# A change to a kernel

A Trainium2 kernel in raw Bass. Each change is traced through the code before it is run; then its result is given, and at the end why.

## The inputs

From the reference program:

~~~python
kernel_name = 'mk_vit_tower_cls_d2_tok_img512_r4_6244b1'
~~~

The reference program's inputs, by name, type and shape:

~~~text
x: float32 [32, 3, 64, 64]
cls_tok: float32 [1, 1, 128]
L0_tok_W: float32 [128, 768]
L0_tok_b: float32 [128]
L0_attn_wq: complex64 [8, 16, 16]
L0_attn_wk: complex64 [8, 16, 16]
L0_attn_wv: complex64 [8, 16, 16]
L0_attn_w1: complex64 [128, 128]
L0_attn_w2: complex64 [128, 128]
L0_attn_gn_scale: float32 [128]
L0_attn_gn_bias: float32 [128]
L0_ffn_gate_w: float32 [8, 128]
L0_ffn_gate_b: float32 [8]
L0_ffn_sw1: float32 [2, 512, 128]
L0_ffn_sb1: float32 [2, 512]
L0_ffn_sw2: float32 [2, 128, 512]
L0_ffn_sb2: float32 [2, 128]
L0_ffn_rw1: float32 [8, 512, 128]
L0_ffn_rb1: float32 [8, 512]
L0_ffn_rw2: float32 [8, 128, 512]
L0_ffn_rb2: float32 [8, 128]
L1_attn_w_qkv: float32 [128, 1536]
L1_attn_b_qkv: float32 [1536]
L1_attn_th1: float32 [8, 8]
L1_attn_th2: float32 [8, 8]
L1_attn_w_out: float32 [512, 128]
L1_attn_b_out: float32 [128]
L1_ffn_Wg: float32 [128, 32]
L1_ffn_W1: float32 [32, 128, 128]
L1_ffn_b1: float32 [32, 128]
L1_ffn_W2: float32 [32, 128, 128]
L1_ffn_b2: float32 [32, 128]
~~~

## The kernel

This version passes the check below. Parts that the changes do not touch are left out, as marked.

~~~python
from contextlib import ExitStack
import numpy as np
import concourse.bass as bass
from concourse import mybir
F32 = mybir.dt.float32
I32 = mybir.dt.int32
U32 = mybir.dt.uint32
F32R = mybir.dt.float32r
BF16 = mybir.dt.bfloat16
ALU = mybir.AluOpType
ACT = mybir.ActivationFunctionType
AX = mybir.AxisListType
B, S, D = 32, 17, 128
T = B * S
IMGS = 7
GT = IMGS * S
G = -(-T // GT)
KC = 6
H, E16 = 8, 16
EA, FF, FC = 10, 512, 4
NS = 2
ER = EA - NS
BS = 128
# ... lines 24 to 27 left out
ROOMS = 64 * BS
# ... lines 29 to 31 left out
WRING = 8
# ... lines 33 to 35 left out
SHARED_BANKS = (6, 7, 2, 3, 6)
# ... lines 37 to 39 left out
GRPS = 8
PER = B // GRPS
Q = 32
TP = T + Q - S
# ... lines 44 to 50 stand in the diff
PAIRS = EM // 2
ROOM = 64
RS = 44
TAKEN = 48
WHOLE = 112
WHOLE_LAST = 64
REC = 16
HALF_STEP = 16384
# ... lines 59 to 68 stand in the diff
SPLIT = 2 * GT
TURN_BANK = (5, 0, 4, 0)
FILL_BANK = (0, None, None, None)
VG_BANKS = (5, 6, 7, 5, 6)
EPS = 1e-5
def rows(g):
    return min(GT, T - g * GT)
def cols(g):
    return slice(g * GT, g * GT + rows(g))
def build(nc, dram, out):
    with ExitStack() as ctx:
        def sb(name, shape, dt=F32):
            return ctx.enter_context(nc.sbuf_tensor(name, shape, dt))
        def sb_in(scope, name, shape, dt=F32):
            return scope.enter_context(nc.sbuf_tensor(name, shape, dt))
        def sem(name):
            return ctx.enter_context(nc.semaphore(name))
        ps = ctx.enter_context(nc.psum_tensor("ps", [128, 8, 512], F32))
        ident = sb("ident", [128, 128])
# ... lines 88 to 106 left out
        filler = sb("filler", [128, 512], BF16)
# ... lines 108 to 113 left out
        b_out = sb("b_out", [GT, D])
        router_w = sb("router_w", [128, EM])
        before = sb("before", [GT, GT], BF16)
# ... lines 117 to 120 left out
        row_kept = sb("row_kept", [128, 1])
        rec = sb("rec", [GT, G, 2, REC])
        rec_in = sb("rec_in", [128, PAIRS, REC])
        slot_w = sb("slot_w", [128, PAIRS])
# ... lines 125 to 127 left out
        bn = sb("bn", [GT, G, 6])
        mv = sb("mv", [GT, G, 2])
        ln_rstd = sb("ln_rstd", [GT, G])
        top8 = sb("top8", [GT, G, 8])
# ... lines 132 to 148 left out
        pair_w = sb("pair_w", [GT, G, 2])
        marks2 = sb("marks2", [GT, G, 2, EM], BF16)
        place_of = sb("place_of", [GT, 2, EM])
# ... lines 152 to 159 stand in the diff
        sm_max = sb("sm_max", [128, GRPS, H])
        sm_sum = sb("sm_sum", [128, GRPS, H])
        probs = sb("probs", [128, GRPS, H, Q])
# ... lines 163 to 166 left out
        m1 = sb("m1", [128, EM, D])
        m2 = sb("m2", [128, EM, D])
        moe_b2 = sb("moe_b2", [128, PAIRS, D])
        slot_pos = sb("slot_pos", [GT, EM, RS])
        token_no = sb("token_no", [128, T])
        x_hi = sb("x_hi", [GT, G, D], F32R)
        x_lo = sb("x_lo", [GT, G, D], F32R)
# ... lines 174 to 202 left out
        with ExitStack() as hidden0:
# ... lines 204 to 212 left out
            w_f = sb_in(hidden0, "w_f", [128, H, D])
        with ExitStack() as attention1:
            keysT = sb_in(attention1, "keysT", [128, H, T])
            heldT = sb_in(attention1, "heldT", [128, H, T])
            xq = sb_in(attention1, "xq", [128, GRPS, D])
            sm_e = sb_in(attention1, "sm_e", [128, GRPS, H, S])
            probsT = sb_in(attention1, "probsT", [128, GRPS, H, Q])
            in_slot = sb_in(attention1, "in_slot", [GT, 2, EM, RS], F32R)
# ... lines 221 to 226 stand in the diff
        yT = sb("yT", [128, T])
        small = ["patch_w", "embed_ind", "embed_rows", "ident", "w_proj", "w_vg", "w_ret_out",
                 "gn_scale", "gn_bias", "parity", "decay", "centre_w", "gate_w", "gate_b", "iota", "b1_cols", "b2_all", "sb2_all", "route_c", "room_base", "pair_ids", "spare_row",
                 "w_t", "th1_q", "th2_v", "w_out", "b_out", "router_w", "before", "ones", "moe_b1",
                 "m1", "m2", "slot_base", "row_kept", "rec", "slot_pos", "token_no"]
        together = (("m1", "m2"), ("w_ret_out", "centre_w", "gate_w", "gate_b", "iota", "route_c", "b1_cols", "sb2_all", "pair_ids", "spare_row"),
# ... lines 233 to 253 left out
        stats_ready = sem("stats_ready")
# ... lines 255 to 284 left out
        picks_ready = sem("picks_ready")
# ... lines 286 to 321 left out
        wf_out = sem("wf_out")
        x_stored = sem("x_stored")
        xq_loaded = sem("xq_loaded")
# ... lines 325 to 327 left out
        dots_read = sem("dots_read")
# ... lines 329 to 332 left out
        held_out = sem("held_out")
        proj1_done = sem("proj1_done")
        h_joined = sem("h_joined")
        pool_set = sem("pool_set")
# ... lines 337 to 344 stand in the diff
        in_slot_ready = sem("in_slot_ready")
        gathered = sem("gathered")
        x2T_ends = sem("x2T_ends")
        x2T_mid = sem("x2T_mid")
        scattered2 = sem("scattered2")
        rec_loaded = sem("rec_loaded")
        slot_w_ready = sem("slot_w_ready")
        up2_done = sem("up2_done")
        hid2_ready = sem("hid2_ready")
        down2_done = sem("down2_done")
# ... lines 355 to 360 stand in the diff
        h_settled = sem("h_settled")
        low_out = sem("low_out")
        high_out = sem("high_out")
# ... lines 364 to 380 left out
        def load_rest(eng, tile, rest_sem):
            eng.dma_start(tile[WHOLE:GT, 0:LAST, :, :].rearrange("p g k d -> p g (k d)"),
                          pair_rows()[0:LAST * GT].rearrange("(g p) c -> p g c", p=GT)[WHOLE:GT]).then_inc(rest_sem, 16)
            eng.dma_start(tile[WHOLE_LAST:rows(LAST), LAST, :, :].rearrange("p k d -> p (k d)"),
                          pair_rows()[LAST * GT + WHOLE_LAST:T]).then_inc(rest_sem, 16)
# ... lines 386 to 389 left out
        def here(eng, *names):
            for n in names:
                eng.wait_ge(loaded[n], landed[n])
# ... lines 393 to 395 left out
        def _(sp):
            def load(name, dst, src):
                sp.dma_start(dst, src).then_inc(loaded[name], 16)
# ... lines 399 to 417 left out
            for half in range(2):
                at = (1 + half) * HALF_STEP
# ... lines 420 to 439 left out
            for b in range(ER, NB):
                at = sp.value_load(room_at[0:1, b - ER:b - ER + 1], min_val=0, max_val=ROOMS - BS)
# ... lines 442 to 464 left out
            for half in range(2):
                at = (1 + half) * HALF_STEP
# ... lines 467 to 472 left out
        def _(pool):
# ... lines 474 to 506 left out
            def gates(g):
                n = rows(g)
                pool.wait_ge(silu_ready, g + 1)
                nc.gpsimd.tensor_tensor(gate_s[0:n, g, :], gate[0:n, g, :], gn_scale[0:n, :],
                                        ALU.mult).then_inc(gates_ready, 1)
                nc.gpsimd.tensor_tensor(gate_o[0:n, g, :], gate[0:n, g, :], gn_bias[0:n, :],
                                        ALU.mult).then_inc(gates_ready, 1)
# ... lines 514 to 533 left out
            nc.gpsimd.tensor_scalar(before16[:], before[:], 16.0, None, ALU.mult).then_inc(pool_set, 1)
            nc.gpsimd.tensor_scalar(ones16[:], ones[:], 16.0, None, ALU.mult).then_inc(pool_set, 1)
            here(pool, "pair_ids")
            nc.gpsimd.tensor_copy(xm[:, :, :, D:D + 1].bitcast(I32).rearrange("p g k a -> p (g k) a"),
                                  pair_ids[:].unsqueeze(2)).then_inc(ids_ready, 1)
# ... lines 539 to 545 left out
            def low_part(g):
                n = rows(g)
                pool.wait_ge(hi_ready, g + 1)
                nc.gpsimd.tensor_tensor(x_lo[0:n, g, :], xm[0:n, g, 0, 0:D], x_hi[0:n, g, :].bitcast(F32),
                                        ALU.subtract).then_inc(lo_ready, 1)
            def scatter2(g):
                n = rows(g)
                pool.wait_ge(slot_ready, g + 1)
                pool.wait_ge(weight_ready, g + 1)
                for k in range(2):
# ... lines 556 to 578 stand in the diff
                for g in groups:
                    act.wait_ge(xn_turned, layer * G + g + 1)
                    nc.scalar.copy(xT[:, cols(g)], ps[:, TURN_BANK[layer] + g % 2, 0:rows(g)]).then_inc(xT_ready, 1)
            here(act, "w_proj")
            nc.scalar.mul(w_neg[:], w_proj[:, 3, :], -1.0).then_inc(proj_negated, 1)
            act.wait_ge(score_done, 2)
            nc.scalar.copy(w_score[:, 0, :], ps[:, 7, 0:128]).then_inc(score_out, 1)
# ... lines 586 to 588 left out
            nc.scalar.copy(halves(qT0[:, 0, :]), ps[:, 0:2, 0:HALF]).then_inc(proj_out, 1)
            def values_out0(g):
                n = rows(g)
                act.wait_ge(vg_done, g + 1)
                nc.scalar.copy(vg[0:n, g, :], ps[0:n, VG_BANKS[g], 0:2 * D + E16]).then_inc(vg_out, 1)
# ... lines 594 to 602 left out
            def squares(g):
                n = rows(g)
                act.wait_ge(yc_done, g + 1)
                nc.scalar.activation(sq[0:n, g % 2, :, 0:E16], ps[0:n, 5, 0:D].rearrange("p (h e) -> p h e", h=H), ACT.Square,
                                     scale=E16 ** -0.5).then_inc(sq_ready, 1)
# ... lines 608 to 612 left out
            def z_out(g):
                act.wait_ge(z_turned, g + 1)
                nc.scalar.copy(zT[:, cols(g)], ps[:, 6, 0:rows(g)]).then_inc(zT_ready, 1)
            def deviation(g, nth=1):
                act.wait_ge(aggr_ready, nth * G + g + 1)
                nc.scalar.activation(ln_std[:, g:g + 1], mv[:, g, 1:2], ACT.Sqrt, bias=eps_col[:, 0:1]).then_inc(std_ready, 1)
            def second_copy(g, nth=1):
                act.wait_ge(xn_ready, nth * G + g + 1)
                act.wait_ge(ids_ready, 1)
                nc.scalar.copy(xm[0:rows(g), g, 1, 0:D], xm[0:rows(g), g, 0, 0:D]).then_inc(xm_ready, 1)
# ... lines 623 to 673 left out
            for b in range(NB):
# ... lines 675 to 677 left out
                for c in range(FC):
                    nc.scalar.activation(hid_b[:, b % RING, c, :], ps[:, b % 2, c * BS:(c + 1) * BS], ACT.Gelu,
                                         bias=w_ring[:, b % WRING, FF + c:FF + c + 1]).then_inc(block_hid, 1)
            act.wait_ge(top_shifted, 1)
            nc.scalar.activation(top_e[:], top_e[:], ACT.Exp).then_inc(top_exp, 1)
            def mixed_out(half):
                act.wait_ge(m_done, half + 1)
                nc.scalar.mul(m_x[:, 4 * half:4 * half + 4, :].rearrange("p g d -> p (g d)"), ps[:, half, :],
                              DH ** -0.5).then_inc(m_out, 1)
            def folded_out(half):
                act.wait_ge(wf_done, half + 1)
                nc.scalar.copy(w_f[:, 4 * half:4 * half + 4, :].rearrange("p g d -> p (g d)"),
                               ps[:, 2 + half, :]).then_inc(wf_out, 1)
            def keys_to(half, g):
                act.wait_ge(keys_done, H * half + g + 1)
                nc.scalar.copy(keysT[:, g, half * HALF:(half + 1) * HALF],
                               ps[:, A_BANKS[g % len(A_BANKS)], 0:HALF]).then_inc(keys_out, 1)
            def exponents(b):
                act.wait_ge(dots_read, b + 1)
                own = sm_e[:, BATCH * b:BATCH * b + BATCH]
                nc.scalar.activation(own, own, ACT.Exp).then_inc(sme_ready, 1)
            def held_to(grp):
                at = (grp % BATCH) * H * S
                act.wait_ge(held_done, grp // BATCH + 1)
                nc.scalar.copy(heldT[:, :, PER * S * grp:PER * S * (grp + 1)].rearrange("p h (i q) -> p i h q", i=PER),
                               ps[:, 4:4 + PER, at:at + H * S].rearrange("p i (h q) -> p i h q", h=H)
                               ).then_inc(held_out, 1)
# ... lines 705 to 715 left out
            exponents(0)
            keys_to(1, 6)
# ... lines 718 to 730 stand in the diff
                nc.scalar.copy(x_hi[0:n, g, :], xm[0:n, g, 0, 0:D]).then_inc(hi_ready, 1)
            def router_out(g):
                act.wait_ge(xn_turned, 3 * G + g + 1)
# ... lines 734 to 778 stand in the diff
            act.dma_start(out[:, SPLIT:T], yT[:, SPLIT:T]).then_inc(stored, 16)
        @blk.vector
        def _(dve):
            steps = [0]
            def step(ins):
                steps[0] += 1
                ins.then_inc(dve_step, 1)
                dve.wait_ge(dve_step, steps[0])
            def stats(nth, g):
                dve.wait_ge(h_joined, nth * G + g + 1)
                nc.vector.bn_stats(bn[:, g, :], h[:, g, :]).then_inc(stats_ready, 1)
            def aggregate(nth, g):
                dve.wait_ge(stats_ready, nth * G + g + 1)
                nc.vector.bn_aggr(mv[:, g, :], bn[:, g, :]).then_inc(aggr_ready, 1)
            def variance(nth, g):
                dve.wait_ge(aggr_ready, nth * G + g + 1)
                nc.vector.tensor_scalar(ln_var[:, g:g + 1], mv[:, g, 1:2], EPS, None,
                                        ALU.add).then_inc(var_ready, 1)
            def normalise(nth, g):
                width = D if nth == 0 else D - 1
                dve.wait_ge(rstd_ready, max(nth - 1, 0) * G + g + 1)
                nc.vector.tensor_scalar(xn[:, g, 0:width], h[:, g, 0:width], mv[:, g, 0:1], ln_rstd[:, g:g + 1],
                                        ALU.subtract, ALU.mult).then_inc(xn_ready, 1)
            def layernorm(nth, join):
                for t in range(G + 4):
                    if t < G:
                        join(t).then_inc(h_joined, 1)
# ... lines 806 to 808 left out
            nc.vector.memset(filler[:], 1.0).then_inc(filler_ready, 1)
# ... lines 810 to 816 left out
            for s_ in range(2):
                nc.vector.tensor_scalar(kT[:, s_, :], xT[:, 0:T], parity[:, s_:s_ + 1], None, ALU.mult).then_inc(x_masked, 1)
# ... lines 819 to 878 left out
            def place(g, count):
                n = rows(g)
                dve.wait_ge(room_done, g + count)
                at = ps[0:n, 4, 0:count * ER].rearrange("p (g e) -> p g e", e=ER).unsqueeze(2).to_broadcast([n, count, 2, ER])
# ... lines 883 to 967 left out
            def block_biased(b):
                if b < ER:
                    bias = b2_all[:, b, :]
                else:
                    own = dve.value_load(block_of[0:1, b - ER:b - ER + 1], min_val=0, max_val=ER - 1)
                    bias = b2_all[:, bass.ds(own, 1), :].rearrange("p a d -> p (a d)")
# ... lines 974 to 1013 left out
            def experts_joined(g):
# ... lines 1015 to 1018 left out
                nc.vector.scalar_tensor_tensor(h[0:n, g, :], o_tok[0:n, g, 0, :], pair_w[0:n, g, 0:1], h[0:n, g, :],
                                               ALU.mult, ALU.add).then_inc(first_added, 1)
            def pair_joined(g):
                n = rows(g)
                dve.wait_ge(first_added, g + 1)
                nc.vector.scalar_tensor_tensor(h[0:n, g, :], o_tok[0:n, g, 1, :], pair_w[0:n, g, 1:2],
                                               h[0:n, g, :], ALU.mult, ALU.add).then_inc(h_joined, 1)
# ... lines 1026 to 1044 left out
            def shifted(b):
# ... lines 1046 to 1050 left out
                nc.vector.tensor_tensor(sm_e[:, own], dots, sm_max[:, own].unsqueeze(3).to_broadcast(shape),
                                        ALU.subtract).then_inc(dots_read, 1)
            def softmaxed(b):
# ... lines 1054 to 1056 left out
                step(nc.vector.tensor_reduce(sm_sum[:, own], sm_e[:, own], AX.X, ALU.add))
                step(nc.vector.reciprocal(sm_sum[:, own], sm_sum[:, own]))
                nc.vector.tensor_tensor(probs[:, own, :, 0:S], sm_e[:, own], sm_sum[:, own].unsqueeze(3).to_broadcast(shape),
                                        ALU.mult).then_inc(probs_ready, 1)
# ... lines 1061 to 1075 stand in the diff
                n = rows(g)
                dve.wait_ge(logits_done, G + g + 1)
                own = ps[0:n, ROUTER_BANK[g], GT:GT + EM]
                step(nc.vector.max(top8[0:n, g, :], own))
                nc.vector.max_index(top_i[0:n, g, :], top8[0:n, g, :], own).then_inc(picks_ready, 1)
            def mark2(g):
                n = rows(g)
                shape = [n, 2, EM]
                dve.wait_ge(picks_ready, G + g + 1)
                nc.vector.tensor_tensor(marks2[0:n, g], iota[0:n].unsqueeze(1).to_broadcast(shape),
                                        top_i[0:n, g, 0:2].unsqueeze(2).to_broadcast(shape),
                                        ALU.is_equal).then_inc(pick_marked, 1)
            def place2(g):
# ... lines 1089 to 1093 left out
                nc.vector.tensor_tensor(picked_at[0:n, g, :], place_of[0:n, 0, :], place_of[0:n, 1, :],
                                        ALU.add).then_inc(at_ready, 1)
                with nc.allow_low_precision(reason="whole numbers below 2**24"):
                    nc.vector.tensor_reduce(slot[0:n, g, :], place_of[0:n], AX.X, ALU.add).then_inc(slot_ready, 1)
            def slots_marked(g):
                n = rows(g)
                if g == 0:
                    here(dve, "slot_pos", "token_no")
# ... lines 1102 to 1121 stand in the diff
            softmaxed(1)
            shifted(2)
            shifted(3)
# ... lines 1125 to 1193 stand in the diff
                                               h[0:n, g, :], ALU.mult, ALU.add).then_inc(h_settled, 1)
            dve.wait_ge(moe_b2_loaded, 32)
            def pair_biased(j):
# ... lines 1197 to 1220 stand in the diff
        def _(pe):
            def mm(out_, lhsT, rhs, first=True, last=True):
                return nc.tensor.matmul(out_, lhsT, rhs, start=first, stop=last)
            def turn(ready, base, src, turned, evacuated, after=False, bank=5, banks=2, groups=range(G), between=None,
                     fill_bank=None):
                for g in groups:
# ... lines 1227 to 1230 left out
                    nc.tensor.transpose(ps[0:src.shape[2], bank + g % banks, 0:n], src[0:n, g, :],
                                        ident[0:n, 0:n]).then_inc(turned, 1)
                    if between is not None and g >= 1:
                        between(g - 1)
                    if fill_bank is not None and g < G - 1:
                        fill(2, fill_bank)
            def turn_tokens(layer, groups=range(G), between=None):
                turn(xn_ready, [layer * G + g + 1 for g in range(G)], xn, xn_turned, (xT_ready, layer * G),
                     bank=TURN_BANK[layer], banks=2, groups=groups, between=between, fill_bank=FILL_BANK[layer])
            def fill(count, bank):
                for _ in range(count):
                    mm(ps[:, bank, :], filler[:, 0:128], filler[:])
            pe.wait_ge(filler_ready, 1)
            fill(6, 7)
            here(pe, "patch_w")
            for c in range(KC - 1):
                pe.wait_ge(patches_loaded[c], 16)
                for g in range(G):
                    mm(ps[0:rows(g), g, 0:D], patchesT[:, c, cols(g)], patch_w[:, c, :], c == 0, False)
            here(pe, "embed_ind", "embed_rows")
# ... lines 1251 to 1270 left out
            def values_gates(g):
                if g >= 3:
                    pe.wait_ge(silu_ready, g - 2)
                mm(ps[0:rows(g), VG_BANKS[g], 0:3 * D], xT[:, cols(g)], w_vg[:]).then_inc(vg_done, 1)
            def scores(g):
                n = rows(g)
                for r in range(4):
# ... lines 1278 to 1280 left out
                    for j in range(2):
                        dst = ps[0:n, r, 0:4 * GT].rearrange("p (j a n) -> p j a n", j=2, a=2)[:, j, :, 0:n]
                        last = mm(dst, kT[own, j, cols(g)], qT0[own, :, cols(g)])
                    last.then_inc(s_done, 1)
            def retain(g):
# ... lines 1286 to 1290 left out
                for j in range(2):
                    for a in range(2):
                        for r in range(4):
                            at = a * D + (2 * r + j) * E16
# ... lines 1295 to 1334 left out
            def first_logits(g):
                if g >= 2:
                    pe.wait_ge(picks_ready, g - 1)
                dst = ps[0:rows(g), 2 + g % 2, 0:ER]
# ... lines 1339 to 1341 left out
            def rooms_of(g, count):
# ... lines 1343 to 1347 left out
                for own in range(g, g + count):
                    dst = ps[0:n, 4, (own - g) * ER:(own - g + 1) * ER]
# ... lines 1350 to 1413 left out
            def shared_down(g):
                n = rows(g)
                dst = ps[0:n, SHARED_BANKS[g], 0:D]
# ... lines 1417 to 1483 left out
            def turn_second(g):
                turn(xn_ready, [2 * G + f + 1 for f in range(G)], xn, xn_turned, (xT_ready, 2 * G),
                     bank=TURN_BANK[2], groups=(g,))
            def keys(half, g):
                nth = H * half + g
                if nth == 2:
                    pe.wait_ge(m_out, 2)
                if nth >= len(A_BANKS):
                    pe.wait_ge(keys_out, nth + 1 - len(A_BANKS))
# ... lines 1493 to 1498 stand in the diff
                        last = mm(ps[Q * i:Q * i + Q, DOTS_BANK[b], s_ * H * S:(s_ + 1) * H * S].rearrange(
                            "p (h m) -> p h m", h=H), xT[:, at:at + Q], keysT[:, :, at:at + S])
                last.then_inc(dots_done, 1)
            def held(b):
                pe.wait_ge(probsT_ready, b + 1)
                if b >= 1:
                    pe.wait_ge(held_out, BATCH * b)
                for s_ in range(BATCH):
                    grp = BATCH * b + s_
                    for i in range(PER):
                        last = mm(ps[:, 4 + i, s_ * H * S:(s_ + 1) * H * S].rearrange("p (h q) -> p h q", h=H),
                                  xq[Q * i:Q * i + Q, grp, :], probsT[Q * i:Q * i + Q, grp, :, 0:S])
                last.then_inc(held_done, 1)
            def project(g):
                n = rows(g)
# ... lines 1514 to 1535 stand in the diff
                dst = ps[0:n, ROUTER_BANK[g], GT + EM:GT + 2 * EM]
                pe.wait_ge(picks_ready, G + g + 1)
                mm(dst, ones[0:2, 0:n], slot_base[:], True, False)
# ... lines 1539 to 1542 left out
                for k in range(2):
                    last = mm(dst, before16[0:n, 0:n], marks2[0:n, g, k, :], False, k == 1)
                last.then_inc(rank2_done, 1)
            def gather(g):
                n = rows(g)
                pe.wait_ge(hi_ready, g + 1)
# ... lines 1549 to 1565 stand in the diff
                shared_down(g)
            mixed(1)
# ... lines 1568 to 1584 left out
            pe.wait_ge(keys_out, 2 * H - 2)
            folded(0)
# ... lines 1587 to 1603 stand in the diff
            router_turn(1)
# ... lines 1605 to 1622 stand in the diff
            here(pe, "m1", "m2")
            def pair_up(j):
                if j == 0:
                    pe.wait_ge(x2T_ends, 1)
                elif 2 * j + 1 == BANK_OF_EXPERTS:
                    pe.wait_ge(x2T_mid, 1)
                elif 2 * j == 2 * BANK_OF_EXPERTS:
                    pe.wait_ge(x2T_ends, 2)
# ... lines 1631 to 1638 stand in the diff
                if j >= 2:
                    pe.wait_ge(o2_ready, j - 1)
                for half in range(2):
                    last = mm(ps[ROOM * half:ROOM * (half + 1), DOWN_BANK[j % 2], 0:D], hid2[:, 2 * j + half, :], m2[:, 2 * j + half, :])
                last.then_inc(down2_done, 1)
            def pair_summed(j):
                pe.wait_ge(of_token_ready, j + 1)
                pe.wait_ge(o2_hi_ready, j + 1)
                for i, own in enumerate((slice(0, SPLIT), slice(SPLIT, T))):
                    for part in (o2_hi, o2_lo):
# ... lines 1649 to 1655 stand in the diff
                if j < PAIRS - 1:
                    last.then_inc(summed, 1)
            def residual(g):
                n = rows(g)
# ... lines 1660 to 1679 stand in the diff
    x = i["x"].reshape(B, 3, 4, 16, 4, 16).transpose(1, 3, 5, 0, 2, 4).reshape(3 * 256, B, 16)
    xp = np.zeros((3 * 256, B, S), f)
# ... lines 1682 to 1688 left out
    def parts(w):
# ... lines 1690 to 1693 left out
    for hh in range(H):
# ... lines 1695 to 1707 left out
    at = np.arange(GT)
# ... lines 1709 to 1726 left out
    slots = np.arange(EM)[:, None]
    a["slot_base"] = np.stack([HALF_STEP * (1 + np.arange(EM) % 2), np.arange(EM) // 2]).astype(f)
    at_rank = np.arange(RS)[None, :]
    a["slot_pos"] = np.where(at_rank < CAP, HALF_STEP * (1 + slots % 2) + slots // 2 + REC * at_rank, -1).astype(f).reshape(-1)
    a["token_no"] = np.arange(T, dtype=f)
# ... lines 1732 to 1737 stand in the diff
    a["w2_s"] = i["L0_ffn_sw2"].reshape(NS, D, FC, 128).transpose(3, 0, 2, 1)
    a["b1_cols"] = i["L0_ffn_sb1"].reshape(NS * FC, 128).T
# ... lines 1740 to 1770 left out
~~~

## The check

Each version is built for the chip and then run in the instruction-level simulator with its race detector on. The run must end, and the outputs must be finite and agree with the reference within bounds. A version can fail by a data race, a semaphore race, a deadlock, NaN or inf, wrong values, a read of memory that it has not written, or a refusal by the build. The simulator fills memory that was never written with NaN and refuses most reads of bytes that still belong to an earlier tile.

## Change 1, to the kernel above

~~~diff
--- before.py
+++ after.py
@@ -44,7 +44,7 @@
 BATCH = 2
 BATCHES = GRPS // BATCH
 A_BANKS = (2, 3, 6, 7)
-DOTS_BANK = (0, 1, 4, 5)
+DOTS_BANK = (0, 1, 0, 1)
 OUT_BANK = (0, 3)
 EM = 32
 CAP = int(np.ceil(1.25 * 2 * T / EM))
@@ -59,10 +59,12 @@
 BANK_OF_EXPERTS = 11
 GATHER_BANKS = (5, 6, 7)
 CRING = 3
-AHEAD = 6
-LATE = 4
+AHEAD = 9
+EARLY_HI = 2
 LAST = G - 1
-ROUTER_BANK = (1, 2, 4, 1, 2)
+ROUTER_BANK = (1, 2, 1, 2, 1)
+BANK_EXPERTS = ((0, 11), (11, 22), (22, EM))
+WIN = 4
 UP_BANK = (0, 1)
 DOWN_BANK = (2, 5)
 SUM_BANK = (3, 4)
@@ -152,8 +154,8 @@
         picked_at = sb("picked_at", [GT, G, EM])
         slot = sb("slot", [GT, G, 2], U32)
         slot_in = sb("slot_in", [GT, G, 2], U32)
-        gap = sb("gap", [GT, G])
-        gap_sum = sb("gap_sum", [GT, G])
+        pair_sum = sb("pair_sum", [GT, G])
+        slot_sum = sb("slot_sum", [128, PAIRS])
         carried_w = sb("carried_w", [GT, G, 2])
         carried = sb("carried", [GT, G])
         fallback = sb("fallback", [GT, G])
@@ -221,6 +223,7 @@
             of_token = sb_in(attention1, "of_token", [128, CRING, T], F32R)
             o2_hi = sb_in(attention1, "o2_hi", [128, PAIRS, D], F32R)
             o2_lo = sb_in(attention1, "o2_lo", [128, PAIRS, D], F32R)
+            o2_w = sb_in(attention1, "o2_w", [128, WIN, D])
         x2T = sb("x2T", [128, EM, RS])
         hid2 = sb("hid2", [128, EM, ROOM])
         o2_sb = sb("o2_sb", [128, PAIRS, D])
@@ -337,8 +340,6 @@
         rank2_done = sem("rank2_done")
         slot_ready = sem("slot_ready")
         at_ready = sem("at_ready")
-        gap_ready = sem("gap_ready")
-        gap_exp = sem("gap_exp")
         weight_ready = sem("weight_ready")
         hi_ready = sem("hi_ready")
         lo_ready = sem("lo_ready")
@@ -355,6 +356,7 @@
         moe_b2_loaded = sem("moe_b2_loaded")
         o2_ready = sem("o2_ready")
         o2_hi_ready = sem("o2_hi_ready")
+        o2_scaled = sem("o2_scaled")
         o2_lo_ready = sem("o2_lo_ready")
         of_token_ready = sem("of_token_ready")
         summed = sem("summed")
@@ -556,23 +558,29 @@
                     nc.gpsimd.indirect_dma_start(
                         rec_rows[:], bass.IndirectOffsetOnAxis(ap=slot[0:n, g, k:k + 1], axis=0),
                         rec[0:n, g, k, :], None).then_inc(scattered2, 16)
+            def result_low(j):
+                pool.wait_ge(o2_hi_ready, j + 1)
+                nc.gpsimd.tensor_tensor(o2_lo[:, j, :], o2_w[:, j % WIN, :], o2_hi[:, j, :].bitcast(F32),
+                                        ALU.subtract).then_inc(o2_lo_ready, 1)
             pool.wait_ge(dots_done, BATCHES)
             nc.gpsimd.memset(hid2[:], 0.0).then_inc(pool_set, 1)
             here(pool, "row_kept", "rec")
             rstd(3, (0, 1))
             low_part(0)
             rstd(3, (2,))
+            low_part(1)
             scatter2(0)
-            low_part(1)
             rstd(3, (3,))
+            low_part(2)
             scatter2(1)
-            low_part(2)
             rstd(3, (4,))
+            low_part(3)
             scatter2(2)
-            low_part(3)
             low_part(4)
             scatter2(3)
             scatter2(4)
+            for j in range(PAIRS):
+                result_low(j)
         @blk.scalar
         def _(act):
             def turn_out(layer, groups=range(G)):
@@ -718,13 +726,17 @@
             keys_to(1, 7)
             exponents(1)
             folded_out(0)
+            exponents(2)
+            exponents(3)
             held_to(0)
             held_to(1)
-            exponents(2)
-            exponents(3)
             folded_out(1)
-            for grp in range(2, GRPS):
-                held_to(grp)
+            held_to(2)
+            held_to(3)
+            def attended(g):
+                n = rows(g)
+                act.wait_ge(stats_ready, 3 * G + g + 1)
+                nc.scalar.copy(h[0:n, g, :], ps[0:n, OUT_BANK[g % 2], 0:D]).then_inc(h_joined, 1)
             def high_part(g):
                 n = rows(g)
                 act.wait_ge(xn_ready, 3 * G + g + 1)
@@ -734,45 +746,68 @@
                 nc.scalar.copy(xT[:, cols(g)], ps[:, ROUTER_BANK[g], 0:rows(g)]).then_inc(xT_ready, 1)
             def gap_exponent(g):
                 n = rows(g)
-                act.wait_ge(gap_ready, g + 1)
-                nc.scalar.activation(gap[0:n, g:g + 1], gap[0:n, g:g + 1], ACT.Exp).then_inc(gap_exp, 1)
+                act.wait_ge(picks_ready, G + g + 1)
+                parts = rec[0:n, g].rearrange("p k c -> p (k c)")[:, 2:REC + 2:REC - 1]
+                nc.scalar.activation(parts, top8[0:n, g, 0:1].to_broadcast([n, 2]), ACT.Exp, bias=top8[0:n, g, 1:2],
+                                     scale=-1.0).then_inc(weight_ready, 1)
+            attended(0)
+            held_to(4)
+            held_to(5)
+            router_out(0)
+            attended(1)
+            held_to(6)
+            held_to(7)
             high_part(0)
-            router_out(0)
+            gap_exponent(0)
+            attended(2)
+            router_out(1)
             high_part(1)
-            gap_exponent(0)
-            router_out(1)
+            gap_exponent(1)
+            attended(3)
+            router_out(2)
             high_part(2)
-            gap_exponent(1)
-            router_out(2)
-            high_part(3)
             gap_exponent(2)
             router_out(3)
-            high_part(4)
+            attended(4)
+            high_part(3)
             gap_exponent(3)
             router_out(4)
+            high_part(4)
             gap_exponent(4)
-            act.wait_ge(gathered, G - 1 + 2)
-            nc.scalar.copy(x2T[:, BANK_OF_EXPERTS:2 * BANK_OF_EXPERTS, :].rearrange("p e r -> p (e r)"),
-                           ps[:, GATHER_BANKS[1], 0:BANK_OF_EXPERTS * RS]).then_inc(x2T_mid, 1)
+            def slots_out(i):
+                own = slice(i * BANK_OF_EXPERTS, min((i + 1) * BANK_OF_EXPERTS, EM))
+                width = (own.stop - own.start) * RS
+                act.wait_ge(gathered, LAST + i + 1)
+                return nc.scalar.copy(x2T[:, own, :].rearrange("p e r -> p (e r)"), ps[:, GATHER_BANKS[i], 0:width])
+            slots_out(0).then_inc(x2T_ends, 1)
+            slots_out(2).then_inc(x2T_ends, 1)
             here(act, "moe_b1")
             act.wait_ge(pool_set, 3)
             def rectified(j):
                 act.wait_ge(up2_done, j + 1)
                 for half in range(2):
                     e = 2 * j + half
-                    nc.scalar.activation(hid2[:, e, 0:RS], ps[:, UP_BANK[j % 2], ROOM * half:ROOM * half + RS],
+                    nc.scalar.activation(hid2[:, e, 0:RS], ps[:, UP_BANK[j % 2], 3 * RS * half:3 * RS * half + RS],
                                          ACT.Relu, bias=moe_b1[:, e:e + 1]).then_inc(hid2_ready, 1)
             def result_high(j):
                 act.wait_ge(o2_ready, j + 1)
-                act.wait_ge(slot_w_ready, 1)
-                nc.scalar.activation(o2_hi[:, j, :], o2_sb[:, j, :], ACT.Copy,
-                                     scale=slot_w[:, j:j + 1]).then_inc(o2_hi_ready, 1)
+                if j == 0:
+                    act.wait_ge(slot_w_ready, 1)
+                if j >= WIN:
+                    act.wait_ge(o2_lo_ready, j - WIN + 1)
+                nc.scalar.activation(o2_w[:, j % WIN, :], o2_sb[:, j, :], ACT.Copy,
+                                     scale=slot_w[:, j:j + 1]).then_inc(o2_scaled, 1)
+                act.wait_ge(o2_scaled, j + 1)
+                nc.scalar.copy(o2_hi[:, j, :], o2_w[:, j % WIN, :]).then_inc(o2_hi_ready, 1)
             for j in range(AHEAD):
                 rectified(j)
+            for j in range(EARLY_HI):
+                result_high(j)
             for j in range(PAIRS):
                 if j + AHEAD < PAIRS:
                     rectified(j + AHEAD)
-                result_high(j)
+                if j + EARLY_HI < PAIRS:
+                    result_high(j + EARLY_HI)
             act.wait_ge(summed, PAIRS - 1 + 2)
             nc.scalar.copy(yT[:, SPLIT:T], ps[:, SUM_BANK[1], 0:T - SPLIT]).then_inc(high_out, 1)
             act.wait_ge(high_out, 1)
@@ -1061,15 +1096,16 @@
                 dve.wait_ge(probs_ready, b + 1)
                 nc.vector.transpose(probsT[:, own].rearrange("p s h q -> p (s h q)"),
                                     probs[:, own].rearrange("p s h q -> p (s h q)")).then_inc(probsT_ready, 1)
-            def attended(g):
+            def stats3(g):
                 n = rows(g)
                 dve.wait_ge(proj1_done, g + 1)
-                nc.vector.tensor_tensor(h[0:n, g, :], ps[0:n, OUT_BANK[g % 2], 0:D], h[0:n, g, :],
-                                        ALU.add).then_inc(h_joined, 1)
-                stats(3, g)
+                nc.vector.bn_stats(bn[0:n, g, :], ps[0:n, OUT_BANK[g % 2], 0:D]).then_inc(stats_ready, 1)
+                aggregate(3, g)
+                variance(3, g)
             def normalised3(g):
                 n = rows(g)
                 dve.wait_ge(rstd_ready, 2 * G + g + 1)
+                dve.wait_ge(h_joined, 3 * G + g + 1)
                 nc.vector.tensor_scalar(xm[0:n, g, 0, 0:D], h[0:n, g, :], mv[0:n, g, 0:1], ln_rstd[0:n, g:g + 1],
                                         ALU.subtract, ALU.mult).then_inc(xn_ready, 1)
             def pick2(g):
@@ -1102,20 +1138,11 @@
                 if g >= 2:
                     dve.wait_ge(gathered, g - 1)
                 dve.wait_ge(at_ready, g + 1)
-                nc.vector.tensor_tensor(in_slot[0:n, g % 2], slot_pos[0:n],
-                                        picked_at[0:n, g, :].unsqueeze(2).to_broadcast([n, EM, RS]),
-                                        ALU.is_equal).then_inc(in_slot_ready, 1)
-            def top_gap(g):
-                n = rows(g)
-                nc.vector.tensor_tensor(gap[0:n, g:g + 1], top8[0:n, g, 1:2], top8[0:n, g, 0:1],
-                                        ALU.subtract).then_inc(gap_ready, 1)
-            def top_weights(g):
-                n = rows(g)
-                dve.wait_ge(gap_exp, g + 1)
-                step(nc.vector.tensor_scalar(gap_sum[0:n, g:g + 1], gap[0:n, g:g + 1], 1.0, None, ALU.add))
-                step(nc.vector.reciprocal(rec[0:n, g, 0, 1:2], gap_sum[0:n, g:g + 1]))
-                nc.vector.tensor_tensor(rec[0:n, g, 1, 1:2], gap[0:n, g:g + 1], rec[0:n, g, 0, 1:2],
-                                        ALU.mult).then_inc(weight_ready, 1)
+                pieces = ((0, EM),) if g < LAST else BANK_EXPERTS
+                for first, past_ in pieces:
+                    nc.vector.tensor_tensor(in_slot[0:n, g % 2, first:past_], slot_pos[0:n, first:past_],
+                                            picked_at[0:n, g, first:past_].unsqueeze(2).to_broadcast([n, past_ - first, RS]),
+                                            ALU.is_equal).then_inc(in_slot_ready, 1)
             shifted(0)
             shifted(1)
             softmaxed(0)
@@ -1125,69 +1152,49 @@
             softmaxed(2)
             softmaxed(3)
             here(dve, "row_kept", "rec")
-            attended(0)
-            aggregate(3, 0)
-            variance(3, 0)
-            attended(1)
+            stats3(0)
             normalised3(0)
-            aggregate(3, 1)
-            variance(3, 1)
+            stats3(1)
             pick2(0)
             mark2(0)
-            top_gap(0)
             normalised3(1)
-            attended(2)
-            aggregate(3, 2)
-            variance(3, 2)
             place2(0)
-            top_weights(0)
-            slots_marked(0)
+            stats3(2)
             pick2(1)
             mark2(1)
-            top_gap(1)
+            slots_marked(0)
             normalised3(2)
-            attended(3)
-            aggregate(3, 3)
-            variance(3, 3)
             place2(1)
-            top_weights(1)
-            slots_marked(1)
+            stats3(3)
             pick2(2)
             mark2(2)
-            top_gap(2)
+            slots_marked(1)
             normalised3(3)
-            attended(4)
-            aggregate(3, 4)
-            variance(3, 4)
             place2(2)
-            top_weights(2)
-            slots_marked(2)
+            stats3(4)
             pick2(3)
             mark2(3)
-            top_gap(3)
             normalised3(4)
+            slots_marked(2)
             place2(3)
-            top_weights(3)
-            slots_marked(3)
             pick2(4)
             mark2(4)
-            top_gap(4)
+            slots_marked(3)
             place2(4)
             slots_marked(4)
-            top_weights(4)
+            dve.wait_ge(gathered, LAST + 2)
+            nc.vector.tensor_copy(x2T[:, BANK_OF_EXPERTS:2 * BANK_OF_EXPERTS, :].rearrange("p e r -> p (e r)"),
+                                  ps[:, GATHER_BANKS[1], 0:BANK_OF_EXPERTS * RS]).then_inc(x2T_mid, 1)
             dve.wait_ge(slot_ready, G)
             step(nc.vector.tensor_scalar(slot_in[:], slot[:], HALF_STEP - 1, None, ALU.bitwise_and))
             dve.wait_ge(weight_ready, G)
+            step(nc.vector.tensor_tensor(pair_sum[:], rec[:, :, 0, 1], rec[:, :, 0, 2], ALU.add))
+            step(nc.vector.reciprocal(pair_sum[:], pair_sum[:]))
             step(nc.vector.scalar_tensor_tensor(carried_w[:], slot_in[:], float(CAP * REC), rec[:, :, :, 1],
                                                 ALU.is_lt, ALU.mult))
             step(nc.vector.tensor_reduce(carried[:], carried_w[:], AX.X, ALU.add))
+            step(nc.vector.tensor_tensor(carried[:], carried[:], pair_sum[:], ALU.mult))
             step(nc.vector.tensor_scalar(fallback[:], carried[:], 1e-12, None, ALU.is_le))
-            dve.wait_ge(gathered, G - 1 + 1)
-            nc.vector.tensor_copy(x2T[:, 0:BANK_OF_EXPERTS, :].rearrange("p e r -> p (e r)"),
-                                  ps[:, GATHER_BANKS[0], 0:BANK_OF_EXPERTS * RS]).then_inc(x2T_ends, 1)
-            dve.wait_ge(gathered, G - 1 + 3)
-            nc.vector.tensor_copy(x2T[:, 2 * BANK_OF_EXPERTS:EM, :].rearrange("p e r -> p (e r)"),
-                                  ps[:, GATHER_BANKS[2], 0:(EM - 2 * BANK_OF_EXPERTS) * RS]).then_inc(x2T_ends, 1)
             for g in range(G):
                 n = rows(g)
                 nc.vector.scalar_tensor_tensor(h[0:n, g, :], xm[0:n, g, 0, 0:D], fallback[0:n, g:g + 1],
@@ -1197,24 +1204,26 @@
                 dve.wait_ge(down2_done, j + 1)
                 nc.vector.tensor_tensor(o2_sb[:, j, :], ps[:, DOWN_BANK[j % 2], 0:D], moe_b2[:, j, :],
                                         ALU.add).then_inc(o2_ready, 1)
-            def result_low(j):
-                dve.wait_ge(o2_hi_ready, j + 1)
-                nc.vector.scalar_tensor_tensor(o2_lo[:, j, :], o2_sb[:, j, :], slot_w[:, j:j + 1],
-                                               o2_hi[:, j, :].bitcast(F32), ALU.mult, ALU.subtract).then_inc(o2_lo_ready, 1)
             def tokens_marked(j):
                 if j >= CRING:
                     dve.wait_ge(summed, j - CRING + 1)
                 nc.vector.tensor_scalar(of_token[:, j % CRING, :], token_no[:], rec_in[:, j, 0:1], None,
                                         ALU.is_equal).then_inc(of_token_ready, 1)
-            for j in range(LATE):
+            for j in range(AHEAD - 2):
                 pair_biased(j)
             dve.wait_ge(rec_loaded, 32)
-            nc.vector.tensor_scalar(slot_w[:], rec_in[:, :, 1], row_kept[:, 0:1], None, ALU.mult).then_inc(slot_w_ready, 1)
+            step(nc.vector.tensor_tensor(slot_sum[:], rec_in[:, :, 1], rec_in[:, :, 2], ALU.add))
+            step(nc.vector.tensor_scalar(slot_sum[:], slot_sum[:], 1e-30, None, ALU.max))
+            step(nc.vector.reciprocal(slot_sum[:], slot_sum[:]))
+            step(nc.vector.tensor_tensor(slot_w[:], rec_in[:, :, 1], slot_sum[:], ALU.mult))
+            nc.vector.tensor_scalar(slot_w[:], slot_w[:], row_kept[:, 0:1], None, ALU.mult).then_inc(slot_w_ready, 1)
+            for j in range(EARLY_HI):
+                tokens_marked(j)
             for j in range(PAIRS):
-                if j + LATE < PAIRS:
-                    pair_biased(j + LATE)
-                tokens_marked(j)
-                result_low(j)
+                if j + AHEAD - 2 < PAIRS:
+                    pair_biased(j + AHEAD - 2)
+                if j + EARLY_HI < PAIRS:
+                    tokens_marked(j + EARLY_HI)
             dve.wait_ge(summed, PAIRS - 1 + 1)
             nc.vector.tensor_copy(yT[:, 0:SPLIT], ps[:, SUM_BANK[0], 0:SPLIT]).then_inc(low_out, 1)
         @blk.tensor
@@ -1493,6 +1502,8 @@
                 mm(ps[:, A_BANKS[g % len(A_BANKS)], 0:HALF], m_x[:, g, :],
                    xT[:, half * HALF:(half + 1) * HALF]).then_inc(keys_done, 1)
             def dots(b):
+                if b >= 2:
+                    pe.wait_ge(dots_read, b - 1)
                 for s_ in range(BATCH):
                     for i in range(PER):
                         at = S * (PER * (BATCH * b + s_) + i)
@@ -1514,22 +1525,25 @@
                 pe.wait_ge(held_out, -(-IMGS * (g + 1) // PER) if g < LAST else GRPS)
                 if g >= 2:
                     pe.wait_ge(h_joined, 3 * G + g - 1)
+                    pe.wait_ge(stats_ready, 3 * G + g - 1)
+                dst = ps[0:n, OUT_BANK[g % 2], 0:D]
                 for hh in range(H):
-                    last = mm(ps[0:n, OUT_BANK[g % 2], 0:D], heldT[:, hh, cols(g)], w_f[:, hh, :], hh == 0, hh == H - 1)
+                    mm(dst, heldT[:, hh, cols(g)], w_f[:, hh, :], hh == 0, False)
+                last = mm(dst, ident[0:n, 0:n], h[0:n, g, :], False, True)
                 last.then_inc(proj1_done, 1)
             def router_turn(g):
                 n = rows(g)
                 pe.wait_ge(xn_ready, 3 * G + g + 1)
-                if g == 2:
-                    pe.wait_ge(held_out, GRPS)
-                elif g >= 3:
-                    pe.wait_ge(slot_ready, g - 2)
+                if g >= 2:
+                    pe.wait_ge(slot_ready, g - 1)
                 nc.tensor.transpose(ps[0:D, ROUTER_BANK[g], 0:n], xm[0:n, g, 0, 0:D], ident[0:n, 0:n]).then_inc(xn_turned, 1)
             def router_logits(g):
                 if g == 0:
                     here(pe, "router_w")
                     pe.wait_ge(pool_set, 2)
                 pe.wait_ge(xT_ready, 3 * G + g + 1)
+                if g == 1:
+                    pe.wait_ge(held_out, GRPS)
                 mm(ps[0:rows(g), ROUTER_BANK[g], GT:GT + EM], xT[:, cols(g)], router_w[:]).then_inc(logits_done, 1)
             def slot_ranks(g):
                 n = rows(g)
@@ -1549,17 +1563,17 @@
                 pe.wait_ge(lo_ready, g + 1)
                 if g == 0:
                     pe.wait_ge(held_out, GRPS)
-                pe.wait_ge(in_slot_ready, g + 1)
-                for i, bank in enumerate(GATHER_BANKS):
-                    own = slice(i * BANK_OF_EXPERTS, min((i + 1) * BANK_OF_EXPERTS, EM))
-                    width = (own.stop - own.start) * RS
+                for i, (first, past_) in enumerate(BANK_EXPERTS):
+                    if i == 0 or g == LAST:
+                        pe.wait_ge(in_slot_ready, g + i + 1)
+                    width = (past_ - first) * RS
                     for part in (x_hi, x_lo):
-                        last = mm(ps[:, bank, 0:width], part[0:n, g, :],
-                                  in_slot[0:n, g % 2, own, :].rearrange("p e r -> p (e r)"),
-                                  g == 0 and part is x_hi, g == G - 1 and part is x_lo)
-                    if g == G - 1:
+                        last = mm(ps[:, GATHER_BANKS[i], 0:width], part[0:n, g, :],
+                                  in_slot[0:n, g % 2, first:past_, :].rearrange("p e r -> p (e r)"),
+                                  g == 0 and part is x_hi, g == LAST and part is x_lo)
+                    if g == LAST:
                         last.then_inc(gathered, 1)
-                if g < G - 1:
+                if g < LAST:
                     last.then_inc(gathered, 1)
             mixed(0)
             for g in range(EARLY, G):
@@ -1587,17 +1601,18 @@
             pe.wait_ge(keys_out, 2 * H)
             dots(2)
             dots(3)
+            pe.wait_ge(xq_loaded, 16 * PER)
+            held(0)
             folded(1)
-            pe.wait_ge(xq_loaded, 16 * PER)
+            held(1)
+            pe.wait_ge(wf_out, 2)
             pe.wait_ge(dots_read, BATCHES)
-            held(0)
-            pe.wait_ge(wf_out, 2)
-            held(1)
+            here(pe, "b_out")
             project(0)
             held(2)
             project(1)
+            router_turn(0)
             held(3)
-            router_turn(0)
             router_logits(0)
             project(2)
             slot_ranks(0)
@@ -1605,18 +1620,22 @@
             router_logits(1)
             project(3)
             slot_ranks(1)
+            router_turn(2)
+            fill(1, 4)
+            router_logits(2)
             gather(0)
-            router_turn(2)
-            router_logits(2)
             project(4)
             slot_ranks(2)
+            router_turn(3)
+            fill(1, 4)
+            router_logits(3)
             gather(1)
-            router_turn(3)
-            router_logits(3)
             slot_ranks(3)
+            router_turn(4)
+            fill(1, 4)
+            router_logits(4)
             gather(2)
-            router_turn(4)
-            router_logits(4)
+            fill(1, 4)
             slot_ranks(4)
             gather(3)
             gather(4)
@@ -1631,8 +1650,8 @@
                 if j >= 2:
                     pe.wait_ge(hid2_ready, 2 * (j - 1))
                 for half in range(2):
-                    last = mm(ps[:, UP_BANK[j % 2], ROOM * half:ROOM * half + RS], m1[:, 2 * j + half, :],
-                              x2T[:, 2 * j + half, :])
+                    last = mm(ps[:, UP_BANK[j % 2], 2 * RS * half:2 * RS * (half + 1)], m1[:, 2 * j + half, :],
+                              x2T[:, 2 * j:2 * j + 2, :].rearrange("p e r -> p (e r)"))
                 last.then_inc(up2_done, 1)
             def pair_down(j):
                 pe.wait_ge(hid2_ready, 2 * (j + 1))
@@ -1649,7 +1668,7 @@
                         if part is o2_lo and i == 0:
                             pe.wait_ge(o2_lo_ready, j + 1)
                         last = nc.tensor.matmul(ps[:, SUM_BANK[i], 0:own.stop - own.start], part[:, j, :],
-                                                of_token[:, j % CRING, own], start=j == 0 and part is o2_hi,
+                                                of_token[:, j % CRING, own], start=False,
                                                 stop=j == PAIRS - 1 and part is o2_lo)
                     if j == PAIRS - 1:
                         last.then_inc(summed, 1)
@@ -1660,20 +1679,20 @@
                 pe.wait_ge(h_settled, g + 1)
                 i = 0 if g < 2 else 1
                 at = g * GT - i * SPLIT
-                mm(ps[:, SUM_BANK[i], at:at + n], h[0:n, g, :], ident[0:n, 0:n], False, False)
+                mm(ps[:, SUM_BANK[i], at:at + n], h[0:n, g, :], ident[0:n, 0:n], g in (0, 2), False)
             pair_up(0)
             pair_up(1)
             for j in range(AHEAD - 2):
                 pair_down(j)
                 pair_up(j + 2)
+                if j >= 2:
+                    residual(j - 2)
             for j in range(PAIRS):
                 if j + AHEAD - 2 < PAIRS:
                     pair_down(j + AHEAD - 2)
                 if j + AHEAD < PAIRS:
                     pair_up(j + AHEAD)
                 pair_summed(j)
-                if 1 <= j <= G:
-                    residual(j - 1)
 def lay_out(i):
     f = np.float32
     a = {}
@@ -1732,6 +1751,8 @@
     a["row_kept"] = (np.arange(128) % ROOM < CAP).astype(f)[:, None]
     rec = np.zeros((GT, G, 2, REC), f)
     rec[:, :, :, 0] = (GT * np.arange(G)[None, :, None] + at[:, None, None])
+    rec[:, :, 0, 1] = 1.0
+    rec[:, :, 1, 2] = 1.0
     a["rec"] = rec.reshape(GT, G * 2 * REC)
     a["iota"] = np.broadcast_to(np.arange(EM, dtype=f), (GT, EM))
     a["w1_s"] = i["L0_ffn_sw1"].transpose(2, 0, 1)
~~~

### Trace

1. The hunks, in order.
   - Constants: DOTS_BANK goes to (0,1,0,1), ROUTER_BANK to (1,2,1,2,1), AHEAD to 9; EARLY_HI=2, BANK_EXPERTS and WIN=4 are new; LATE is gone.
   - SBUF: gap and gap_sum become pair_sum and slot_sum; o2_w is added in attention1. Semaphores: gap_ready and gap_exp go, o2_scaled arrives.
   - Pool: result_low moves here; low_part and scatter2 are reordered.
   - ACT: attended, gap_exponent into rec, slots_out, o2_w in result_high, and a new order.
   - DVE: stats3 from PSUM, pieces in slots_marked, a new order, sums and reciprocals.
   - PE: a dots wait, h added by identity in project, router waits, gather pieces, fills in bank 4, an 88-column pair_up, residuals moved before the sums.
   - lay_out: rec[...,0,1]=1 and rec[...,1,2]=1.

2. Sizes: T=544, GT=119, G=5, last group 68 rows, PAIRS=16, RS=44, CAP=43. o2_w adds 4·128·4 = 2048 B per partition at the end of attention1. The total cannot be formed from the printed lines. x2T, hid2 and o2_sb come after the scope and appear to reuse its first 22 KB, under keysT and heldT, so o2_w lies clear of them. If it lies over a hidden0 buffer such as w_f, its first write follows slot_w_ready, long after project.

3. Does dots(2) overwrite bank 0 before it is read? It waits `dots_read, b - 1` = 1, and dots(3) waits 2. shifted increments that on its last read. On DVE shifted(2) follows softmaxed(0) and (1), which need only exponents(0) and (1). ACT's exponents(2) waits for dots_read 3, from a PE dots that precedes held(0). No cycle. held(0) writes banks 4 to 7 after keys_out 2H, and dots no longer uses 4 and 5.

4. project(0) writes bank 0 after `dots_read, BATCHES`; project(1) writes bank 3 after wf_out 2. router_turn(0) in bank 1 follows dots_read 4, and router_turn(1) in bank 2 follows wf_out. router_turn(2) waits slot_ready 1, so place2(0) has finished with bank 1; g=3 waits 2 and g=4 waits 3. The xT copy of the same bank precedes those logits.

5. project accumulates 8 products, the first with start, then `ident[0:n,0:n]` times h, giving h plus attention in [n,128]. All operands printed are F32. h's earlier writer: pair_joined on DVE precedes the normalisation that PE consumed. A b_out addition, if there is one, is in left-out lines; PE also waits b_out and, in held(0), probsT_ready from late DVE work. Nothing printed contradicts the read.

6. stats3 reads the bank on DVE; attended waits `stats_ready, 3 * G + g + 1` before reading it on ACT. The Trainium skill says that even two readers of one bank and quadrant collide, and this wait separates them. project(2) in bank 0 waits h_joined 16 and stats_ready 16, so both are done. attended overwrites h after proj1_done, through stats_ready. ACT increments h_joined only after DVE's fifteen, which are long complete. normalised3 waits h_joined.

7. Deadlock through the router section.
   - held(2) needs held_out 4 and held(3) needs 6; ACT issues held_to(4) and (5) after attended(0), which needs project(0) only.
   - router_turn(0) needs normalised3(0): Pool's rstd and attended(0), with no later PE work.
   - attended(1) needs project(1), issued before router_turn(0).
   - router_out(1) sits behind gap_exponent(0), which needs router_logits(0), and attended(2), which needs project(2) and stats3(2). DVE reaches stats3(2) after place2(0), and slot_ranks(0) is issued before router_turn(1).
   - router_out(2) sits behind attended(3): project(3), and stats3(3) after place2(1), with slot_ranks(1) before router_turn(2).
   - attended(4) follows router_out(3); normalised3(4) needs it and rstd 4, which sits behind Pool's scatter2(1) and low_part(2). Those need weight_ready 2 and hi_ready 3, both earlier on ACT.
   - slots_marked(2), (3) and (4) wait gathered 1, 2 and 3; gathers 0, 1 and 2 are reached without them. The section closes.

8. Gather counts: in_slot_ready reaches 4 after g=3, then 5, 6, 7. The last gather waits g+i+1 = 5, 6, 7. gathered is 4, then 5, 6, 7; slots_out(0) waits 5, slots_out(2) waits 7, and DVE's middle copy waits 6. Widths 484, 484 and 440 fit a bank.

9. gap_exponent slices 2:18:15, so columns 2 and 17: rec[k=0,2] and rec[k=1,1] get e = exp(top1−top0). The first record holds (1,e), the second (e,1). Column 1 over the sum of columns 1 and 2 gives 1/(1+e) and e/(1+e), the previous weights. The carried sum is multiplied by 1/(1+e). Rows 68 and up of the last group keep a sum of 1. Are unfilled records safe in column 2? The spare-row filling is left out; the 1e-30 maximum handles zeros, and column 1 already had to be finite. rec is loaded before ACT writes it, through DVE's `here` and picks_ready.

10. pair_up: half 0 writes columns 0:88, half 1 writes 88:176, over experts (2j,2j+1). Wanted are 0:44 and 132:176; rectified reads 3·44·half = 0 and 132. Pair 5 covers experts 10 and 11 and waits x2T_mid; pair 11 starts at 22 and waits x2T_ends 2. Correct.

11. SUM banks: could residual's start wipe sums, or a sum land first? PE issues residual(0..4) at j=2..6 of the prologue, before pair_summed(0). residual(0) clears bank 3 and residual(2) bank 4; the others write disjoint columns whose bits are clear, hence overwrite. The covered columns are 0:238 and 0:306, exactly those summed. Per the Trainium skill start clears the whole bank on the quadrants written; all 128 partitions are written, and matmuls complete in order. Fill in bank 4 comes earlier, after held_out GRPS in router_logits(1), and is cleared again. Bank 3's readers precede h_settled.

12. The final pipeline: PE's prologue makes downs 0..6 and ups 0..8; ACT rectifies 0..8; DVE biases 0..6, then forms slot_w. h_settled precedes the biases on DVE, so the residual waits close. Iteration j: down(j+7) needs o2_ready j+6, from DVE iteration j−2. tokens_marked(j+2) needs summed j, meaning pair_summed(j−1). In the middle, j=5: ACT's result_high(7) waits o2_lo_ready 4, from Pool's result_low(3). The last trips only drop work; summed ends at 15+2.

13. o2_w slot: ACT writes it, waits o2_scaled, copies to o2_hi and increments o2_hi_ready. Pool reads both after that, and PE waits o2_lo_ready. Reuse at j≥4 waits o2_lo_ready j−3, which also follows ACT's own copy. Pool touches SBUF only.

14. Weighing: no fault is established. Remaining exposure is the unseen SBUF total and the left-out writer of h and filler of the records. The riskiest new access is the pair of reads of the OUT_BANK result by DVE and ACT, closed by attended's stats_ready wait and project's two waits. A pass is forecast.

Verdict before the run: it passes the check (chance of passing: 80 in 100).

### Result

The version passed the check. It also gave the right result on a Trainium2 chip.

## Why change 1 passed

A near version failed with a data race:

~~~text
PsumBankConflict: PSUM bank conflict (core 0): Activation READ(ps) and the earlier DVE READ(ps) both use PSUM bank 0, partitions 0-31, and nothing orders them: the earlier instruction is DVE instruction #252 and engine Activation is only synchronized with DVE instructions through #243.
Prior Instruction I-1712 : DVE BNStats wait:S[proj1_done]>=1 out=[dt.float32@bn_set:[[30, 119], [1, 6]]] in=[dt.float32@ps_set:[[4096, 119], [1, 128]]]  update:S[stats_ready]++1
Current Instruction I-898 : ACT TensorCopy wait:S[proj1_done]>=1 out=[dt.float32@h_set:[[640, 119], [1, 128]]] in=[dt.float32@ps_set:[[4096, 119], [1, 128]]]  update:S[h_joined]++1
~~~

From that version to this one (the hunks that bear on the fault; 8 others are left out):

~~~diff
--- before.py
+++ after.py
@@ -737,5 +736,5 @@
             def attended(g):
                 n = rows(g)
-                act.wait_ge(proj1_done, g + 1)
+                act.wait_ge(stats_ready, 3 * G + g + 1)
                 nc.scalar.copy(h[0:n, g, :], ps[0:n, OUT_BANK[g % 2], 0:D]).then_inc(h_joined, 1)
             def high_part(g):
~~~

The easiest break is the pair of readers of `OUT_BANK`. `stats3(g)` runs `bn_stats` on DVE and `attended(g)` runs `nc.scalar.copy` on ACT, both from `ps[0:n, OUT_BANK[g % 2], 0:D]`. The Trainium skill's PSUM page counts ACT and DVE reads of one bank and quadrant at the same time as a collision, reads against reads included.

The line that separates them is `act.wait_ge(stats_ready, 3 * G + g + 1)`. `bn_stats` increments `stats_ready` on completion, so ACT reads only afterwards. For g up to 2 the next user of the bank, `project(g + 2)`, waits on both `h_joined` and `stats_ready`.

In the near version the line was `act.wait_ge(proj1_done, g + 1)`. Its message names I-1712, DVE BNStats, and I-898, ACT TensorCopy. Both wait `S[proj1_done]>=1` and read bank 0, partitions 0-31, so one matmul released both readers and nothing ordered them. Both readers were ordered after the PE result; the message reports only the missing order between the two readers.

The trace in hindsight. Step 6 decided it: it named the DVE and ACT readers and the `stats_ready` wait, with project(2) at h_joined 16 and stats_ready 16, which recount correctly.

Step 7 is false at "which needs project(0) only": attended(0) waits `stats_ready` 16, so it also needs DVE's stats3(0). That runs after proj1_done 1 and the `here(dve, "row_kept", "rec")` wait, so the section still closes.

The counts in steps 8, 10, 11 and 12 hold.

Open doubts in steps 2, 5 and 9 rested on left-out lines: the SBUF total, a b_out addition and the filling of the records. The pass settles that the build found space and that the values agree; the chip run also gave the right result.

To carry over. When a change makes a second engine read a PSUM result that another engine also reads, check that one reader waits on the other's completion; a shared wait on the producing matmul orders neither against the other.
